# Reordering of the tile pipeline's tail on all three compute engines, with the last tile's pair features transposed and consumed in two stages

A Trainium2 kernel in raw Bass, reviewed for correctness before it was run.

## The reference

~~~python
import numpy as np
import jax
import jax.numpy as jnp
def _softmax(x, axis=-1):
    return jax.nn.softmax(x, axis=axis)
def _gelu(x):
    return jax.nn.gelu(x, approximate=True)
def _silu(x):
    return jax.nn.silu(x)
def _sigmoid(x):
    return jax.nn.sigmoid(x)
def _layernorm(x, axis=-1, eps=1e-05):
    m = jnp.mean(x, axis=axis, keepdims=True)
    v = jnp.var(x, axis=axis, keepdims=True)
    return (x - m) / jnp.sqrt(v + eps)
def _scatter_add(tgt, idx, src, axis=0):
    return tgt.at[idx].add(src)
def _segment_sum(src, seg, n):
    return jax.ops.segment_sum(src, seg, n)
kernel_name = 'mk_dlrm_tower_d1_rec_r8_9a555a'
def setup_inputs(seed: int=0):
    np.random.seed(seed)
    _w = jnp.asarray
    def _rec_inputs():
        import jax
        import jax.numpy as jnp
        _tk = jax.random.key(seed)
        ids = jnp.stack([jax.random.randint(jax.random.fold_in(_tk, 200 + f), (512,), 0, v, jnp.int32) for f, v in enumerate([125000, 1000, 12500, 12500, 1250, 1000, 1250, 12500, 1000, 1000, 1000, 1250, 1000, 1000, 1000, 12500, 1000, 12500, 1250, 1000, 1250, 12500, 12500, 1250, 1250, 1000])], axis=1)
        tbl_0 = 0.05 * jax.random.normal(jax.random.fold_in(_tk, 500 + 0), (125000, 128), jnp.float32)
        tbl_1 = 0.05 * jax.random.normal(jax.random.fold_in(_tk, 500 + 1), (1000, 128), jnp.float32)
        tbl_2 = 0.05 * jax.random.normal(jax.random.fold_in(_tk, 500 + 2), (12500, 128), jnp.float32)
        tbl_3 = 0.05 * jax.random.normal(jax.random.fold_in(_tk, 500 + 3), (12500, 128), jnp.float32)
        tbl_4 = 0.05 * jax.random.normal(jax.random.fold_in(_tk, 500 + 4), (1250, 128), jnp.float32)
        tbl_5 = 0.05 * jax.random.normal(jax.random.fold_in(_tk, 500 + 5), (1000, 128), jnp.float32)
        tbl_6 = 0.05 * jax.random.normal(jax.random.fold_in(_tk, 500 + 6), (1250, 128), jnp.float32)
        tbl_7 = 0.05 * jax.random.normal(jax.random.fold_in(_tk, 500 + 7), (12500, 128), jnp.float32)
        tbl_8 = 0.05 * jax.random.normal(jax.random.fold_in(_tk, 500 + 8), (1000, 128), jnp.float32)
        tbl_9 = 0.05 * jax.random.normal(jax.random.fold_in(_tk, 500 + 9), (1000, 128), jnp.float32)
        tbl_10 = 0.05 * jax.random.normal(jax.random.fold_in(_tk, 500 + 10), (1000, 128), jnp.float32)
        tbl_11 = 0.05 * jax.random.normal(jax.random.fold_in(_tk, 500 + 11), (1250, 128), jnp.float32)
        tbl_12 = 0.05 * jax.random.normal(jax.random.fold_in(_tk, 500 + 12), (1000, 128), jnp.float32)
        tbl_13 = 0.05 * jax.random.normal(jax.random.fold_in(_tk, 500 + 13), (1000, 128), jnp.float32)
        tbl_14 = 0.05 * jax.random.normal(jax.random.fold_in(_tk, 500 + 14), (1000, 128), jnp.float32)
        tbl_15 = 0.05 * jax.random.normal(jax.random.fold_in(_tk, 500 + 15), (12500, 128), jnp.float32)
        tbl_16 = 0.05 * jax.random.normal(jax.random.fold_in(_tk, 500 + 16), (1000, 128), jnp.float32)
        tbl_17 = 0.05 * jax.random.normal(jax.random.fold_in(_tk, 500 + 17), (12500, 128), jnp.float32)
        tbl_18 = 0.05 * jax.random.normal(jax.random.fold_in(_tk, 500 + 18), (1250, 128), jnp.float32)
        tbl_19 = 0.05 * jax.random.normal(jax.random.fold_in(_tk, 500 + 19), (1000, 128), jnp.float32)
        tbl_20 = 0.05 * jax.random.normal(jax.random.fold_in(_tk, 500 + 20), (1250, 128), jnp.float32)
        tbl_21 = 0.05 * jax.random.normal(jax.random.fold_in(_tk, 500 + 21), (12500, 128), jnp.float32)
        tbl_22 = 0.05 * jax.random.normal(jax.random.fold_in(_tk, 500 + 22), (12500, 128), jnp.float32)
        tbl_23 = 0.05 * jax.random.normal(jax.random.fold_in(_tk, 500 + 23), (1250, 128), jnp.float32)
        tbl_24 = 0.05 * jax.random.normal(jax.random.fold_in(_tk, 500 + 24), (1250, 128), jnp.float32)
        tbl_25 = 0.05 * jax.random.normal(jax.random.fold_in(_tk, 500 + 25), (1000, 128), jnp.float32)
        _rk = jax.random.fold_in(_tk, 7)
        r_dense_x = -0.000514642 + 1.00011 * jax.random.normal(jax.random.fold_in(_rk, 101), (512, 128), jnp.float32)
        W_top1 = 0.0456912 * jax.random.normal(jax.random.fold_in(_tk, 801), (479, 512), jnp.float32)
        W_top2 = 0.0441942 * jax.random.normal(jax.random.fold_in(_tk, 802), (512, 256), jnp.float32)
        W_top3 = 0.0625 * jax.random.normal(jax.random.fold_in(_tk, 803), (256, 1), jnp.float32)
        b_top1 = jnp.zeros((512,), jnp.float32)
        b_top2 = jnp.zeros((256,), jnp.float32)
        return (r_dense_x, ids, tbl_0, tbl_1, tbl_2, tbl_3, tbl_4, tbl_5, tbl_6, tbl_7, tbl_8, tbl_9, tbl_10, tbl_11, tbl_12, tbl_13, tbl_14, tbl_15, tbl_16, tbl_17, tbl_18, tbl_19, tbl_20, tbl_21, tbl_22, tbl_23, tbl_24, tbl_25, W_top1, b_top1, W_top2, b_top2, W_top3)
    r_dense_x, ids, tbl_0, tbl_1, tbl_2, tbl_3, tbl_4, tbl_5, tbl_6, tbl_7, tbl_8, tbl_9, tbl_10, tbl_11, tbl_12, tbl_13, tbl_14, tbl_15, tbl_16, tbl_17, tbl_18, tbl_19, tbl_20, tbl_21, tbl_22, tbl_23, tbl_24, tbl_25, W_top1, b_top1, W_top2, b_top2, W_top3 = _rec_inputs()
    def _L0_rec_setup():
        import jax, jax.numpy as jnp
        import numpy as np
        F = 26
        D = 128
        B = 2048
        _TRIU_I, _TRIU_J = np.triu_indices(F + 1, k=1)
        _TRIU_I = jnp.asarray(_TRIU_I)
        _TRIU_J = jnp.asarray(_TRIU_J)
        key = jax.random.key(seed)
        k1, k2 = jax.random.split(key)
        sparse_x = jax.random.normal(k1, (B, F, D), dtype=jnp.float32)
        dense_x = jax.random.normal(k2, (B, D), dtype=jnp.float32)
        return {'sparse_x': sparse_x, 'dense_x': dense_x}
    _L0_rec_all = _L0_rec_setup()
    _L0_rec_in = {k: v for k, v in _L0_rec_all.items() if k in ()}
    del _L0_rec_all
    return {'r_dense_x': r_dense_x, 'ids': ids, 'tbl_0': tbl_0, 'tbl_1': tbl_1, 'tbl_2': tbl_2, 'tbl_3': tbl_3, 'tbl_4': tbl_4, 'tbl_5': tbl_5, 'tbl_6': tbl_6, 'tbl_7': tbl_7, 'tbl_8': tbl_8, 'tbl_9': tbl_9, 'tbl_10': tbl_10, 'tbl_11': tbl_11, 'tbl_12': tbl_12, 'tbl_13': tbl_13, 'tbl_14': tbl_14, 'tbl_15': tbl_15, 'tbl_16': tbl_16, 'tbl_17': tbl_17, 'tbl_18': tbl_18, 'tbl_19': tbl_19, 'tbl_20': tbl_20, 'tbl_21': tbl_21, 'tbl_22': tbl_22, 'tbl_23': tbl_23, 'tbl_24': tbl_24, 'tbl_25': tbl_25, 'W_top1': W_top1, 'b_top1': b_top1, 'W_top2': W_top2, 'b_top2': b_top2, 'W_top3': W_top3}
def reference(r_dense_x, ids, tbl_0, tbl_1, tbl_2, tbl_3, tbl_4, tbl_5, tbl_6, tbl_7, tbl_8, tbl_9, tbl_10, tbl_11, tbl_12, tbl_13, tbl_14, tbl_15, tbl_16, tbl_17, tbl_18, tbl_19, tbl_20, tbl_21, tbl_22, tbl_23, tbl_24, tbl_25, W_top1, b_top1, W_top2, b_top2, W_top3):
    import jax
    import jax.numpy as jnp
    def _L0_rec_ref(sparse_x, dense_x):
        import jax, jax.numpy as jnp
        import numpy as np
        F = 26
        D = 128
        B = 2048
        _TRIU_I, _TRIU_J = np.triu_indices(F + 1, k=1)
        _TRIU_I = jnp.asarray(_TRIU_I)
        _TRIU_J = jnp.asarray(_TRIU_J)
        combined = jnp.concatenate([sparse_x, dense_x[:, None, :]], axis=1)
        interact = jnp.einsum('bfd,bgd->bfg', combined, combined)
        return interact[:, _TRIU_I, _TRIU_J]
    e = jnp.stack([tbl_0[ids[:, 0]], tbl_1[ids[:, 1]], tbl_2[ids[:, 2]], tbl_3[ids[:, 3]], tbl_4[ids[:, 4]], tbl_5[ids[:, 5]], tbl_6[ids[:, 6]], tbl_7[ids[:, 7]], tbl_8[ids[:, 8]], tbl_9[ids[:, 9]], tbl_10[ids[:, 10]], tbl_11[ids[:, 11]], tbl_12[ids[:, 12]], tbl_13[ids[:, 13]], tbl_14[ids[:, 14]], tbl_15[ids[:, 15]], tbl_16[ids[:, 16]], tbl_17[ids[:, 17]], tbl_18[ids[:, 18]], tbl_19[ids[:, 19]], tbl_20[ids[:, 20]], tbl_21[ids[:, 21]], tbl_22[ids[:, 22]], tbl_23[ids[:, 23]], tbl_24[ids[:, 24]], tbl_25[ids[:, 25]]], axis=1)
    z = _L0_rec_ref(e, r_dense_x)
    z = z.reshape(z.shape[0], -1)
    h = jnp.concatenate([z, r_dense_x], axis=1)
    h = jnp.maximum(h @ W_top1 + b_top1, 0.0)
    h = jnp.maximum(h @ W_top2 + b_top2, 0.0)
    y = h @ W_top3
    return y
_drawn_inputs = setup_inputs
def setup_inputs(seed=0):
    import zlib
    import numpy as np
    out = dict(_drawn_inputs(seed))
    spreads = {'b_top1': (0.0, 0.1), 'b_top2': (0.0, 0.1)}
    factors = {}
    for name, (base, spread) in spreads.items():
        noise = np.random.default_rng([zlib.crc32(name.encode()), seed]).standard_normal(out[name].shape)
        drawn = base * np.exp(spread * noise) if base else spread * noise
        out[name] = jnp.asarray(drawn.astype(out[name].dtype))
    for name, factor in factors.items():
        out[name] = (out[name] * factor).astype(out[name].dtype)
    return out
~~~

## The kernel before

This version passed the check below.

~~~python
from contextlib import ExitStack
import concourse.bass as bass
from concourse import mybir
P = 128
B = 512
D = 128
NTAB = 26
F = NTAB + 1
DENSE = NTAB
PAIRS = F * (F - 1) // 2
N1, N2 = 512, 256
TILES = B // P
S = 32
SLOTS = P // S
GW = SLOTS * F
GM = (SLOTS - 1) * S + F
QB = 4
GB = S // QB
BANK = 512
ZC = 3
ZK = PAIRS // ZC
C1, C2 = N1 // P, N2 // P
LOOKUP = [1, 5, 8, 9, 10, 12, 13]
NL = len(LOOKUP)
VOC = 1000
VC = 8
VK = VOC // VC
VM = VK // 16 * 16
VA = 2
VD = (VC - VA) // 2
RAW = 3
WARM = 10
ROWB = 3
GATHER = [f for f in range(NTAB) if f not in LOOKUP]
NGA = len(GATHER)
NG = -(-(NGA + 1) // 4)
_parts = [(NGA + 1) * _g // NG for _g in range(NG + 1)]
GROUPS = [([DENSE] + GATHER)[_parts[_g]:_parts[_g + 1]] for _g in range(NG)]
AFTER_TABLE = [[] if _k == 0 else [_k - 1] for _k in range(NL)]
BEFORE = sum(AFTER_TABLE, [])[-1] + 1
LATER = list(range(BEFORE, 2 * NG))
LATER_BANKS = [GB * (_k + 1) // (len(LATER) + 1) for _k in range(len(LATER))]
assert NG <= BEFORE
AHEAD = 2
APACK = 9
def runs(group):
    out = []
    for k, f in enumerate(group):
        if out and out[-1][1] + out[-1][2] == f:
            out[-1][2] += 1
        else:
            out.append([k, f, 1])
    return out
def build(nc, dense, ids, tables, W1, b1, W2, b2, W3, y):
    fp32 = mybir.dt.float32
    fp32r = mybir.dt.float32r
    u32 = mybir.dt.uint32
    i32 = mybir.dt.int32
    ALU = mybir.AluOpType
    ACT = mybir.ActivationFunctionType
    with ExitStack() as ctx:
        def sb(name, shape, dt=fp32):
            return ctx.enter_context(nc.sbuf_tensor(name, shape, dt))
        def ps(name, shape):
            return ctx.enter_context(nc.psum_tensor(name, shape, fp32))
        def sem(name):
            return ctx.enter_context(nc.semaphore(name))
        ids_sb = sb("ids_sb", [P, TILES, NTAB], i32)
        ids_r = sb("ids_r", [P, TILES, NTAB], fp32r)
        rows = sb("rows", [P, ROWB, NGA, D])
        dense_sb = sb("dense_sb", [P, TILES, D])
        ident = sb("ident", [P, P])
        ident_r = sb("ident_r", [P, P], fp32r)
        vnr_i = sb("vnr_i", [P, VC], i32)
        vnr = sb("vnr", [P, VC])
        table_raw = sb("table_raw", [VK, RAW, VC, D])
        table_hi = sb("table_hi", [VK, 2, VC, D], fp32r)
        table_lo = sb("table_lo", [VK, 2, VC, D], fp32r)
        onehot = sb("onehot", [VK, 2, VC, B], fp32r)
        featT = sb("featT", [P, TILES, S, SLOTS, S])
        denseT = sb("denseT", [P, TILES, P])
        gram = sb("gram", [P, 2, F, S])
        gramT = sb("gramT", [P, F, S])
        away = sb("away", [VK, 2, VA, B])
        z = sb("z", [P, 2, PAIRS])
        zT = sb("zT", [ZK, ZC, 2, P])
        w1z = sb("w1z", [ZK, ZC, N1])
        w1d = sb("w1d", [D, N1])
        w2 = sb("w2", [P, C1, N2])
        w3 = sb("w3", [P, C2])
        b1c = sb("b1c", [P, C1])
        b2c = sb("b2c", [P, C2])
        h1T = sb("h1T", [P, 2, C1, P])
        h2T = sb("h2T", [P, 2, C2, P])
        y_row = sb("y_row", [1, P, TILES])
        ps_tp = [ps(f"ps_tp{i}", [P, 4, P]) for i in range(2)]
        ps_gram = [ps(f"ps_gram{i}", [P, BANK]) for i in range(2)]
        ps_z = ps("ps_z", [P, BANK // P, P])
        ps_h1 = [ps(f"ps_h1{i}", [P, TILES, P]) for i in range(2)]
        ps_h2 = ps("ps_h2", [P, BANK // P, P])
        ids_in = sem("ids_in")
        dense_in = sem("dense_in")
        w1_in = sem("w1_in")
        w2_in = sem("w2_in")
        small_in = sem("small_in")
        raw_in = [sem(f"raw_in_{i}") for i in range(RAW)]
        ident_zero = sem("ident_zero")
        ident_ready = sem("ident_ready")
        vnr_ready = sem("vnr_ready")
        rows_in = [[sem(f"rows_in_{t}_{g}") for g in range(NG)] for t in range(TILES)]
        pad_ready = sem("pad_ready")
        rim_ready = sem("rim_ready")
        consts_ready = sem("consts_ready")
        hi_done = sem("hi_done")
        lo_done = sem("lo_done")
        ids_bc = sem("ids_bc")
        onehot_dve = sem("onehot_dve")
        away_done = sem("away_done")
        warm_done = sem("warm_done")
        onehot_act = sem("onehot_act")
        table_done = sem("table_done")
        table_used = sem("table_used")
        group_done = sem("group_done")
        group_used = sem("group_used")
        gram_done = sem("gram_done")
        gram_act = sem("gram_act")
        gram_dve = sem("gram_dve")
        gramT_done = sem("gramT_done")
        z_done = sem("z_done")
        z_act = sem("z_act")
        ztp_done = sem("ztp_done")
        zT_done = sem("zT_done")
        h1_done = sem("h1_done")
        h1_relu = sem("h1_relu")
        h2_done = sem("h2_done")
        h2_relu = sem("h2_relu")
        y_done = sem("y_done")
        y_copied = sem("y_copied")
        y_out = sem("y_out")
        block = ctx.enter_context(nc.Block())
        @block.sync
        def _(sp):
            def load_table(k):
                src = tables[LOOKUP[k]].rearrange("(k c) d -> k c d", c=VC)
                if k >= RAW:
                    sp.wait_ge(hi_done, k - RAW + 1)
                    sp.wait_ge(lo_done, k - RAW + 1)
                sp.dma_start(table_raw[0:VM, k % RAW], src[0:VM]).then_inc(raw_in[k % RAW], 16)
                sp.dma_start(table_raw[VM:VK, k % RAW], src[VM:VK]).then_inc(raw_in[k % RAW], 16)
            sp.dma_start(ids_sb[:, :, :], ids.rearrange("(p t) f -> p t f", t=TILES)).then_inc(ids_in, 16)
            for k in range(RAW):
                load_table(k)
            sp.dma_start(dense_sb[:, :, :], dense.rearrange("(p t) d -> p t d", t=TILES)).then_inc(dense_in, 16)
            for k in range(RAW, NL):
                load_table(k)
            sp.dma_start(w1z[:, :, :], W1[0:PAIRS, :].rearrange("(c k) n -> k c n", c=ZC)).then_inc(w1_in, 16)
            sp.dma_start(w1d[:, :], W1[PAIRS:PAIRS + D, :]).then_inc(w1_in, 16)
            sp.dma_start(w2[:, :, :], W2.rearrange("(c p) n -> p c n", p=P)).then_inc(w2_in, 16)
            with nc.allow_non_contiguous_dma(reason="three short vectors laid along the partitions"):
                sp.dma_start(b1c[:, :], b1.rearrange("(c p) -> p c", p=P)).then_inc(small_in, 16)
                sp.dma_start(b2c[:, :], b2.rearrange("(c p) -> p c", p=P)).then_inc(small_in, 16)
                sp.dma_start(w3[:, :], W3.rearrange("(c p) o -> p (c o)", p=P)).then_inc(small_in, 16)
            sp.wait_ge(y_copied, TILES)
            sp.dma_start(y.rearrange("(a b) o -> a (b o)", a=1), y_row[:, :, :].rearrange("a p t -> a (p t)")
                         ).then_inc(y_out, 16)
            sp.wait_ge(y_out, 16)
        @block.gpsimd
        def _(pool):
            nc.gpsimd.memset(ident[:, :], 0.0).then_inc(ident_zero, 1)
            nc.gpsimd.iota(vnr_i[:, :], pattern=[[1, VC]], base=0, channel_multiplier=VC).then_inc(vnr_ready, 1)
            pool.wait_ge(ident_zero, 1)
            nc.gpsimd.affine_select(out=ident[:, :], in_=ident[:, :], compare_op=ALU.not_equal, fill=1.0,
                                    base=0, pattern=[[-1, P]], channel_multiplier=1).then_inc(ident_ready, 1)
            pool.wait_ge(ident_ready, 1)
            nc.gpsimd.memset(gram[P - S:P, :, :, :], 0.0).then_inc(rim_ready, 1)
            pool.wait_ge(ids_in, 16)
            group_of = {f: g for g, group in enumerate(GROUPS) for f in group}
            for t in range(TILES):
                if t >= ROWB:
                    pool.wait_ge(group_done, NG * (t - ROWB + 1))
                for n, f in enumerate(GATHER):
                    pool.indirect_dma_start(
                        out=rows[:, t % ROWB, n, :], out_offset=None, in_=tables[f],
                        in_offset=bass.IndirectOffsetOnAxis(ap=ids_sb[:, t, f:f + 1].bitcast(u32), axis=0),
                    ).then_inc(rows_in[t][group_of[f]], 16)
        @block.tensor
        def _(pe):
            def broadcast_ids(k):
                f = LOOKUP[k]
                for t in range(TILES):
                    last = nc.tensor.matmul(ps_h1[k % 2][:, t, :], ids_r[:, t, f:f + 1].broadcast_to([P, P]),
                                            ident_r[:, :], start=True, stop=True)
                last.then_inc(ids_bc, 1)
            def lookup(k):
                if k >= 2:
                    pe.wait_ge(table_used, k - 1)
                pe.wait_ge(hi_done, k + 1)
                pe.wait_ge(lo_done, k + 1)
                for c in range(VC):
                    if c in (0, VD):
                        pe.wait_ge(onehot_dve, 2 * k + c // VD + 1)
                    if c == VD and k + 2 < NL:
                        pe.wait_ge(away_done, VA * (k + 1))
                        broadcast_ids(k + 2)
                    if c >= 2 * VD:
                        pe.wait_ge(onehot_act, VA * k + c - 2 * VD + 1)
                    for part in (table_hi, table_lo):
                        last = nc.tensor.matmul(ps_gram[k % 2][:, :], part[:, k % 2, c, :], onehot[:, k % 2, c, :],
                                                start=c == 0 and part is table_hi,
                                                stop=c == VC - 1 and part is table_lo)
                last.then_inc(table_done, 1)
            def transpose_group(n):
                t, g = n // NG, n % NG
                if n >= 2:
                    pe.wait_ge(group_used, n - 1)
                pe.wait_ge(rows_in[t][g], 16 * len([f for f in GROUPS[g] if f != DENSE]))
                for k, f in enumerate(GROUPS[g]):
                    if f == DENSE and t == 0:
                        pe.wait_ge(dense_in, 16)
                    src = dense_sb[:, t, :] if f == DENSE else rows[:, t % ROWB, GATHER.index(f), :]
                    last = nc.tensor.transpose(ps_tp[n % 2][:, k, :], src, ident[:, :])
                last.then_inc(group_done, 1)
            def gram_banks(t, banks):
                if banks[0] == 0:
                    pe.wait_ge(group_used, NG * (t + 1))
                    pe.wait_ge(table_used, NL)
                    if t == 0:
                        pe.wait_ge(pad_ready, 2)
                for g in banks:
                    n = t * GB + g
                    if n >= 2:
                        pe.wait_ge(gram_act, n - 1)
                        pe.wait_ge(gram_dve, n - 1)
                    for k in range(QB):
                        q = g * QB + k
                        last = nc.tensor.matmul(ps_gram[n % 2][0:GM, k * GW:(k + 1) * GW],
                                                featT[:, t, q, :, :].rearrange("d s f -> d (s f)")[:, 0:GM],
                                                featT[:, t, q, :, 0:F], start=True, stop=True)
                    last.then_inc(gram_done, 1)
            def transpose_z(t):
                if t == TILES - 1:
                    pe.wait_ge(z_act, APACK)
                pe.wait_ge(z_done, (F - 1) * (t + 1) - (APACK if t == TILES - 1 else 0))
                if t >= 1:
                    pe.wait_ge(zT_done, t)
                for c in range(ZC):
                    last = nc.tensor.transpose(ps_z[0:ZK, c, :], z[:, t % 2, c * ZK:(c + 1) * ZK], ident[:, :])
                last.then_inc(ztp_done, 1)
            def layer1_dense(t, half):
                if t == 0:
                    pe.wait_ge(w1_in, 32)
                else:
                    pe.wait_ge(h1_relu, C1 * (t - 1) + C1 // 2 * (half + 1))
                for n in range(C1 // 2):
                    m = slice((half * C1 // 2 + n) * P, (half * C1 // 2 + n + 1) * P)
                    nc.tensor.matmul(ps_h1[half][:, n, :], w1d[:, m], denseT[:, t, :], start=n == 0, stop=False)
            def layer1_pairs(t, half):
                pe.wait_ge(zT_done, t + 1)
                for n in range(C1 // 2):
                    m = slice((half * C1 // 2 + n) * P, (half * C1 // 2 + n + 1) * P)
                    for c in range(ZC):
                        last = nc.tensor.matmul(ps_h1[half][:, n, :], w1z[:, c, m], zT[:, c, t % 2, :],
                                                start=False, stop=n == C1 // 2 - 1 and c == ZC - 1)
                last.then_inc(h1_done, 1)
            def layer2(t):
                if t == 0:
                    pe.wait_ge(w2_in, 16)
                else:
                    pe.wait_ge(y_copied, t)
                for c in range(C1):
                    pe.wait_ge(h1_relu, C1 * t + c + 1)
                    for n in range(C2):
                        last = nc.tensor.matmul(ps_h2[:, n, :], w2[:, c, n * P:(n + 1) * P], h1T[:, t % 2, c, :],
                                                start=c == 0 and n == 0, stop=c == C1 - 1 and n == C2 - 1)
                last.then_inc(h2_done, 1)
            def layer3(t):
                pe.wait_ge(h2_relu, C2 * (t + 1))
                if t == 0:
                    pe.wait_ge(small_in, 48)
                for c in range(C2):
                    last = nc.tensor.matmul(ps_h2[0:1, C2, :], w3[:, c:c + 1], h2T[:, t % 2, c, :],
                                            start=c == 0, stop=c == C2 - 1)
                last.then_inc(y_done, 1)
            pe.wait_ge(consts_ready, 3)
            broadcast_ids(0)
            broadcast_ids(1)
            for _ in range(WARM):
                nc.tensor.matmul(ps_z[:, :, :], ident_r[:, :],
                                 ident_r[:, :].rearrange("k (o p) -> k o p", o=1).broadcast_to([P, BANK // P, P]),
                                 start=True, stop=True)
            pe.wait_ge(ident_ready, 1)
            for k in range(NL):
                lookup(k)
                for n in AFTER_TABLE[k]:
                    transpose_group(n)
            at = 0
            for bank, n in zip(LATER_BANKS, LATER):
                gram_banks(0, range(at, bank))
                transpose_group(n)
                at = bank
            gram_banks(0, range(at, GB))
            gram_banks(1, range(0, 4))
            transpose_group(2 * NG)
            gram_banks(1, range(4, GB))
            transpose_z(0)
            transpose_group(2 * NG + 1)
            for t in range(2, TILES):
                for half in range(2):
                    layer1_dense(t - 2, half)
                    layer1_pairs(t - 2, half)
                    transpose_group(NG * t + AHEAD + half)
                layer2(t - 2)
                transpose_z(t - 1)
                if t == TILES - 1:
                    layer1_dense(t - 1, 0)
                    layer1_pairs(t - 1, 0)
                transpose_group(NG * t + NG - 1)
                layer3(t - 2)
                gram_banks(t, range(0, 4))
                if t < TILES - 1:
                    transpose_group(NG * (t + 1))
                gram_banks(t, range(4, GB))
                if t < TILES - 1:
                    transpose_group(NG * (t + 1) + 1)
            t = TILES - 1
            layer1_dense(t - 1, 1)
            layer1_pairs(t - 1, 1)
            layer2(t - 1)
            transpose_z(t)
            for half in range(2):
                layer1_dense(t, half)
            for half in range(2):
                layer1_pairs(t, half)
            layer3(t - 1)
            layer2(t)
            layer3(t)
        @block.scalar
        def _(act):
            def split_hi(k):
                act.wait_ge(raw_in[k % RAW], 32 * (k // RAW + 1))
                if k >= 2:
                    act.wait_ge(table_done, k - 1)
                nc.scalar.copy(table_hi[:, k % 2], table_raw[:, k % RAW]).then_inc(hi_done, 1)
            def write_away(k):
                act.wait_ge(ids_bc, k + 1)
                if k >= 2:
                    act.wait_ge(onehot_act, VA * (k - 1))
                for a in range(VA):
                    nc.scalar.activation(away[:, k % 2, a, :], ps_h1[k % 2][0:VK, :, :].rearrange("k t p -> k (t p)"),
                                         ACT.Abs, scale=-1.0, bias=vnr[0:VK, VC - VA + a:VC - VA + a + 1]
                                         ).then_inc(away_done, 1)
            def write_onehot(k):
                if k >= 2:
                    act.wait_ge(table_done, k - 1)
                for a in range(VA):
                    act.wait_ge(away_done, VA * k + a + 1)
                    nc.scalar.activation(onehot[:, k % 2, VC - VA + a, :], away[:, k % 2, a, :], ACT.Relu, scale=-1.0,
                                         bias=1.0).then_inc(onehot_act, 1)
            def copy_table(k):
                f = LOOKUP[k]
                act.wait_ge(table_done, k + 1)
                nc.scalar.copy(featT[:, :, :, :, f].rearrange("d t q s -> d t s q"),
                               ps_gram[k % 2][:, :].rearrange("d (t s q) -> d t s q", t=TILES, q=S)
                               ).then_inc(table_used, 1)
            def copy_group(n):
                t, g = n // NG, n % NG
                act.wait_ge(group_done, n + 1)
                if DENSE in GROUPS[g]:
                    nc.scalar.copy(denseT[:, t, :], ps_tp[n % 2][:, GROUPS[g].index(DENSE), :])
                for k, f, m in runs(GROUPS[g]):
                    last = nc.scalar.copy(featT[:, t, :, :, f:f + m].rearrange("d q s f -> d f s q"),
                                          ps_tp[n % 2][:, k:k + m, :].rearrange("d f (s q) -> d f s q", q=S))
                last.then_inc(group_used, 1)
            def copy_gram(t, banks):
                if t >= 2:
                    act.wait_ge(gramT_done, t - 1)
                for g in banks:
                    n = t * GB + g
                    act.wait_ge(gram_done, n + 1)
                    for s in (0, 1):
                        src = ps_gram[n % 2][s * S:(s + 1) * S, 0:QB * GW].rearrange(
                            "i (q s j) -> i s j q", q=QB, s=SLOTS)[:, s]
                        last = nc.scalar.copy(gram[s * S:(s + 1) * S, t % 2, :, g * QB:(g + 1) * QB], src)
                    last.then_inc(gram_act, 1)
            def pack_pairs(t, features):
                act.wait_ge(gramT_done, t + 1)
                act.wait_ge(ztp_done, t - 1)
                for j in features:
                    at = j * (2 * F - j - 1) // 2
                    nc.scalar.copy(z[:, t % 2, at:at + F - 1 - j], gramT[:, j, j + 1:F]).then_inc(z_act, 1)
            def relu1(t, half):
                if t == 0:
                    act.wait_ge(small_in, 48)
                act.wait_ge(h1_done, 2 * t + half + 1)
                for n in range(half * C1 // 2, (half + 1) * C1 // 2):
                    nc.scalar.activation(h1T[:, t % 2, n, :], ps_h1[n // 2][:, n % 2, :], ACT.Relu,
                                         bias=b1c[:, n:n + 1]).then_inc(h1_relu, 1)
            def relu2(t):
                act.wait_ge(h2_done, t + 1)
                for n in range(C2):
                    nc.scalar.activation(h2T[:, t % 2, n, :], ps_h2[:, n, :], ACT.Relu,
                                         bias=b2c[:, n:n + 1]).then_inc(h2_relu, 1)
            act.wait_ge(consts_ready, 1)
            nc.scalar.activation(away[:, 0, 0, 0:VC], vnr[0:VK, :], ACT.Abs).then_inc(warm_done, 1)
            act.wait_ge(warm_done, 1)
            act.wait_ge(pad_ready, 1)
            nc.scalar.copy(featT[:, TILES // 2:TILES, :, 0:SLOTS - 1, F:S],
                           featT[:, 0:TILES // 2, :, 0:SLOTS - 1, F:S]).then_inc(pad_ready, 1)
            act.wait_ge(consts_ready, 3)
            write_away(0)
            split_hi(0)
            write_onehot(0)
            write_away(1)
            split_hi(1)
            for k in range(1, NL):
                write_onehot(k)
                if k + 1 < NL:
                    write_away(k + 1)
                    split_hi(k + 1)
                copy_table(k - 1)
                for n in AFTER_TABLE[k - 1]:
                    copy_group(n)
            copy_table(NL - 1)
            for n in AFTER_TABLE[NL - 1]:
                copy_group(n)
            at = 0
            for bank, n in zip(LATER_BANKS, LATER):
                copy_gram(0, range(at, bank))
                copy_group(n)
                at = bank
            copy_gram(0, range(at, GB))
            copy_gram(1, range(0, 4))
            copy_group(2 * NG)
            copy_gram(1, range(4, GB))
            copy_group(2 * NG + 1)
            for t in range(2, TILES):
                for half in range(2):
                    relu1(t - 2, half)
                    copy_group(NG * t + AHEAD + half)
                relu2(t - 2)
                if t == TILES - 1:
                    relu1(t - 1, 0)
                copy_group(NG * t + NG - 1)
                copy_gram(t, range(0, 4))
                if t < TILES - 1:
                    copy_group(NG * (t + 1))
                copy_gram(t, range(4, GB))
                if t < TILES - 1:
                    copy_group(NG * (t + 1) + 1)
            t = TILES - 1
            relu1(t - 1, 1)
            pack_pairs(t, range(APACK))
            relu2(t - 1)
            relu1(t, 0)
            relu1(t, 1)
            relu2(t)
        @block.vector
        def _(dve):
            def split_lo(k):
                dve.wait_ge(hi_done, k + 1)
                if k >= 2:
                    dve.wait_ge(table_done, k - 1)
                nc.vector.tensor_tensor(table_lo[:, k % 2], table_raw[:, k % RAW], table_hi[:, k % 2].bitcast(fp32),
                                        ALU.subtract).then_inc(lo_done, 1)
            def write_onehot(k, starts):
                dve.wait_ge(away_done, VA * (k + 1))
                if k >= 2:
                    dve.wait_ge(table_done, k - 1)
                for c in starts:
                    nc.vector.tensor_tensor(
                        onehot[:, k % 2, c:c + VD, :],
                        ps_h1[k % 2][0:VK, :, :].rearrange("k t (o p) -> k o (t p)", o=1).broadcast_to([VK, VD, B]),
                        vnr[0:VK, c:c + VD].rearrange("k (c o) -> k c o", o=1).broadcast_to([VK, VD, B]),
                        ALU.is_equal).then_inc(onehot_dve, 1)
            def copy_gram(t, banks):
                for g in banks:
                    n = t * GB + g
                    dve.wait_ge(gram_done, n + 1)
                    if g == 0 and t >= 2:
                        dve.wait_ge(gramT_done, t - 1)
                    if n == 0:
                        dve.wait_ge(rim_ready, 1)
                    for s in (2, 3):
                        rows_of = slice(s * S, min((s + 1) * S, GM))
                        src = ps_gram[n % 2][rows_of, 0:QB * GW].rearrange(
                            "i (q s j) -> i s j q", q=QB, s=SLOTS)[:, s]
                        last = nc.vector.tensor_copy(gram[rows_of, t % 2, :, g * QB:(g + 1) * QB], src)
                    last.then_inc(gram_dve, 1)
            def transpose_gram(t):
                dve.wait_ge(gram_act, (t + 1) * GB)
                dve.wait_ge(gram_dve, (t + 1) * GB)
                if t >= 1:
                    dve.wait_ge(z_done, (F - 1) * t)
                nc.vector.transpose(gramT[:, :, :].rearrange("b j i -> b (j i)"),
                                    gram[:, t % 2, :, :].rearrange("p j q -> p (j q)")).then_inc(gramT_done, 1)
            def pack_pairs(t, features):
                dve.wait_ge(gramT_done, t + 1)
                if t >= 2:
                    dve.wait_ge(ztp_done, t - 1)
                for j in features:
                    at = j * (2 * F - j - 1) // 2
                    nc.vector.tensor_copy(z[:, t % 2, at:at + F - 1 - j], gramT[:, j, j + 1:F]).then_inc(z_done, 1)
            def copy_zT(t):
                dve.wait_ge(ztp_done, t + 1)
                if t >= 2:
                    dve.wait_ge(h1_done, 2 * (t - 1))
                nc.vector.tensor_copy(zT[:, :, t % 2, :], ps_z[0:ZK, 0:ZC, :]).then_inc(zT_done, 1)
            def copy_y(t):
                dve.wait_ge(y_done, t + 1)
                nc.vector.tensor_copy(y_row[:, :, t], ps_h2[0:1, C2, :]).then_inc(y_copied, 1)
            dve.wait_ge(vnr_ready, 1)
            nc.vector.tensor_copy(vnr[:, :], vnr_i[:, :]).then_inc(consts_ready, 1)
            dve.wait_ge(ident_ready, 1)
            nc.vector.tensor_copy(ident_r[:, :], ident[:, :]).then_inc(consts_ready, 1)
            nc.vector.memset(featT[:, 0:TILES // 2, :, 0:SLOTS - 1, F:S], 0.0).then_inc(pad_ready, 1)
            dve.wait_ge(ids_in, 16)
            nc.vector.tensor_copy(ids_r[:, :, :], ids_sb[:, :, :]).then_inc(consts_ready, 1)
            dve.wait_ge(consts_ready, 3)
            write_onehot(0, [0])
            split_lo(0)
            write_onehot(0, [VD])
            for k in range(1, NL):
                write_onehot(k, [0])
                split_lo(k)
                write_onehot(k, [VD])
            copy_gram(0, range(GB))
            transpose_gram(0)
            copy_gram(1, range(0, 2))
            pack_pairs(0, range(0, 8))
            copy_gram(1, range(2, 3))
            pack_pairs(0, range(8, 17))
            copy_gram(1, range(3, 4))
            pack_pairs(0, range(17, F - 1))
            copy_gram(1, range(4, GB))
            copy_zT(0)
            transpose_gram(1)
            pack_pairs(1, range(F - 1))
            for t in range(2, TILES):
                copy_zT(t - 1)
                copy_gram(t, range(0, 2))
                copy_y(t - 2)
                copy_gram(t, range(2, GB))
                transpose_gram(t)
                pack_pairs(t, range(F - 1) if t < TILES - 1 else range(APACK, F - 1))
            copy_zT(TILES - 1)
            copy_y(TILES - 2)
            copy_y(TILES - 1)
_INS = ["r_dense_x", "ids"] + [f"tbl_{i}" for i in range(NTAB)] + ["W_top1", "b_top1", "W_top2", "b_top2", "W_top3"]
def kernel(**inputs):
    import numpy as _np
    import concourse.bacc as _bacc
    from concourse import mybir as _mybir
    from concourse.bass_utils import run_bass_kernel_spmd as _run
    nc = _bacc.Bacc("TRN2", target_bir_lowering=False, num_devices=1)
    arrays, aps = {}, []
    for name in _INS:
        a = _np.ascontiguousarray(inputs[name])
        arrays[f"in_{name}"] = a
        aps.append(nc.dram_tensor(f"in_{name}", a.shape, _mybir.dt.from_np(a.dtype), kind="ExternalInput").ap())
    y = nc.dram_tensor("out_y", (B, 1), _mybir.dt.float32, kind="ExternalOutput").ap()
    dense, ids = aps[0:2]
    W1, b1, W2, b2, W3 = aps[2 + NTAB:]
    build(nc, dense, ids, aps[2:2 + NTAB], W1, b1, W2, b2, W3, y)
    r = _run(nc, [arrays], core_ids=[0])
    return r.results[0]["out_y"]
~~~

## The change

The change shortens the tail after the last batch tile. The Scalar engine packs just enough features (`APACK` now derived from `ZK`) to fill the first 117-column chunk of `z`. That chunk is transposed into a free `ps_tp` bank and copied by the Scalar engine while the Vector engine may still be packing the rest, and is multiplied into layer 1 after PE has transposed the other chunks. Tile 2's layers 1 to 3 move ahead of or into tile 3's Gram phase, so that only tile 3's own layers remain at the end.

~~~diff
--- before.py
+++ after.py
@@ -41,9 +41,9 @@
 LATER = list(range(BEFORE, 2 * NG))
 LATER_BANKS = [GB * (_k + 1) // (len(LATER) + 1) for _k in range(len(LATER))]
 assert NG <= BEFORE
 AHEAD = 2
-APACK = 9
+APACK = next(_n for _n in range(F) if _n * (2 * F - _n - 1) // 2 >= ZK)
 def runs(group):
     out = []
     for k, f in enumerate(group):
         if out and out[-1][1] + out[-1][2] == f:
@@ -129,8 +129,10 @@
         z_done = sem("z_done")
         z_act = sem("z_act")
         ztp_done = sem("ztp_done")
         zT_done = sem("zT_done")
+        ztp_first = sem("ztp_first")
+        zT_first = sem("zT_first")
         h1_done = sem("h1_done")
         h1_relu = sem("h1_relu")
         h2_done = sem("h2_done")
         h2_relu = sem("h2_relu")
@@ -237,25 +239,47 @@
                                                 featT[:, t, q, :, :].rearrange("d s f -> d (s f)")[:, 0:GM],
                                                 featT[:, t, q, :, 0:F], start=True, stop=True)
                     last.then_inc(gram_done, 1)
             def transpose_z(t):
-                if t == TILES - 1:
-                    pe.wait_ge(z_act, APACK)
-                pe.wait_ge(z_done, (F - 1) * (t + 1) - (APACK if t == TILES - 1 else 0))
+                pe.wait_ge(z_done, (F - 1) * (t + 1))
                 if t >= 1:
                     pe.wait_ge(zT_done, t)
                 for c in range(ZC):
                     last = nc.tensor.transpose(ps_z[0:ZK, c, :], z[:, t % 2, c * ZK:(c + 1) * ZK], ident[:, :])
                 last.then_inc(ztp_done, 1)
+            def transpose_last_z():
+                t = TILES - 1
+                pe.wait_ge(z_act, APACK)
+                nc.tensor.transpose(ps_tp[0][0:ZK, 0, :], z[:, t % 2, 0:ZK], ident[:, :]).then_inc(ztp_first, 1)
+                pe.wait_ge(z_done, (F - 1) * (t + 1) - APACK)
+                pe.wait_ge(zT_done, t)
+                for c in range(1, ZC):
+                    last = nc.tensor.transpose(ps_z[0:ZK, c, :], z[:, t % 2, c * ZK:(c + 1) * ZK], ident[:, :])
+                last.then_inc(ztp_done, 1)
+            def layer1_last_pairs():
+                t = TILES - 1
+                for c in range(ZC):
+                    if c == 0:
+                        pe.wait_ge(zT_first, 1)
+                    if c == 1:
+                        pe.wait_ge(zT_done, t + 1)
+                    for half in range(2):
+                        for n in range(C1 // 2):
+                            m = slice((half * C1 // 2 + n) * P, (half * C1 // 2 + n + 1) * P)
+                            last = nc.tensor.matmul(ps_h1[half][:, n, :], w1z[:, c, m], zT[:, c, t % 2, :],
+                                                    start=False, stop=n == C1 // 2 - 1 and c == ZC - 1)
+                        if c == ZC - 1:
+                            last.then_inc(h1_done, 1)
             def layer1_dense(t, half):
                 if t == 0:
                     pe.wait_ge(w1_in, 32)
                 else:
                     pe.wait_ge(h1_relu, C1 * (t - 1) + C1 // 2 * (half + 1))
                 for n in range(C1 // 2):
                     m = slice((half * C1 // 2 + n) * P, (half * C1 // 2 + n + 1) * P)
                     nc.tensor.matmul(ps_h1[half][:, n, :], w1d[:, m], denseT[:, t, :], start=n == 0, stop=False)
-            def layer1_pairs(t, half):
+            def layer1(t, half):
+                layer1_dense(t, half)
                 pe.wait_ge(zT_done, t + 1)
                 for n in range(C1 // 2):
                     m = slice((half * C1 // 2 + n) * P, (half * C1 // 2 + n + 1) * P)
                     for c in range(ZC):
@@ -305,34 +329,33 @@
             transpose_z(0)
             transpose_group(2 * NG + 1)
             for t in range(2, TILES):
                 for half in range(2):
-                    layer1_dense(t - 2, half)
-                    layer1_pairs(t - 2, half)
-                    transpose_group(NG * t + AHEAD + half)
+                    layer1(t - 2, half)
+                transpose_group(NG * t + AHEAD)
+                transpose_z(t - 1)
                 layer2(t - 2)
-                transpose_z(t - 1)
                 if t == TILES - 1:
-                    layer1_dense(t - 1, 0)
-                    layer1_pairs(t - 1, 0)
+                    layer1(t - 1, 0)
+                transpose_group(NG * t + AHEAD + 1)
+                layer3(t - 2)
+                if t == TILES - 1:
+                    layer1(t - 1, 1)
+                    layer2(t - 1)
                 transpose_group(NG * t + NG - 1)
-                layer3(t - 2)
                 gram_banks(t, range(0, 4))
                 if t < TILES - 1:
                     transpose_group(NG * (t + 1))
+                else:
+                    layer3(t - 1)
                 gram_banks(t, range(4, GB))
                 if t < TILES - 1:
                     transpose_group(NG * (t + 1) + 1)
             t = TILES - 1
-            layer1_dense(t - 1, 1)
-            layer1_pairs(t - 1, 1)
-            layer2(t - 1)
-            transpose_z(t)
             for half in range(2):
                 layer1_dense(t, half)
-            for half in range(2):
-                layer1_pairs(t, half)
-            layer3(t - 1)
+            transpose_last_z()
+            layer1_last_pairs()
             layer2(t)
             layer3(t)
         @block.scalar
         def _(act):
@@ -435,23 +458,28 @@
             copy_group(2 * NG + 1)
             for t in range(2, TILES):
                 for half in range(2):
                     relu1(t - 2, half)
-                    copy_group(NG * t + AHEAD + half)
+                copy_group(NG * t + AHEAD)
                 relu2(t - 2)
                 if t == TILES - 1:
                     relu1(t - 1, 0)
+                copy_group(NG * t + AHEAD + 1)
+                if t == TILES - 1:
+                    relu1(t - 1, 1)
+                    relu2(t - 1)
                 copy_group(NG * t + NG - 1)
                 copy_gram(t, range(0, 4))
                 if t < TILES - 1:
                     copy_group(NG * (t + 1))
                 copy_gram(t, range(4, GB))
                 if t < TILES - 1:
                     copy_group(NG * (t + 1) + 1)
             t = TILES - 1
-            relu1(t - 1, 1)
             pack_pairs(t, range(APACK))
-            relu2(t - 1)
+            act.wait_ge(ztp_first, 1)
+            act.wait_ge(h1_done, 2 * (t - 1))
+            nc.scalar.copy(zT[:, 0, t % 2, :], ps_tp[0][0:ZK, 0, :]).then_inc(zT_first, 1)
             relu1(t, 0)
             relu1(t, 1)
             relu2(t)
         @block.vector
@@ -503,9 +531,10 @@
             def copy_zT(t):
                 dve.wait_ge(ztp_done, t + 1)
                 if t >= 2:
                     dve.wait_ge(h1_done, 2 * (t - 1))
-                nc.vector.tensor_copy(zT[:, :, t % 2, :], ps_z[0:ZK, 0:ZC, :]).then_inc(zT_done, 1)
+                c = 1 if t == TILES - 1 else 0
+                nc.vector.tensor_copy(zT[:, c:ZC, t % 2, :], ps_z[0:ZK, c:ZC, :]).then_inc(zT_done, 1)
             def copy_y(t):
                 dve.wait_ge(y_done, t + 1)
                 nc.vector.tensor_copy(y_row[:, :, t], ps_h2[0:1, C2, :]).then_inc(y_copied, 1)
             dve.wait_ge(vnr_ready, 1)
@@ -536,15 +565,16 @@
             transpose_gram(1)
             pack_pairs(1, range(F - 1))
             for t in range(2, TILES):
                 copy_zT(t - 1)
-                copy_gram(t, range(0, 2))
                 copy_y(t - 2)
-                copy_gram(t, range(2, GB))
+                copy_gram(t, range(0, 5))
+                if t == TILES - 1:
+                    copy_y(t - 1)
+                copy_gram(t, range(5, GB))
                 transpose_gram(t)
                 pack_pairs(t, range(F - 1) if t < TILES - 1 else range(APACK, F - 1))
             copy_zT(TILES - 1)
-            copy_y(TILES - 2)
             copy_y(TILES - 1)
 _INS = ["r_dense_x", "ids"] + [f"tbl_{i}" for i in range(NTAB)] + ["W_top1", "b_top1", "W_top2", "b_top2", "W_top3"]
 def kernel(**inputs):
     import numpy as _np
~~~

## The check

The check is the build for the chip, then a run in the instruction-level simulator with its race detector on. The run must end, and the outputs must be finite and agree with the reference within bounds. The ways it can end:

A. it passes
B. a data race: two accesses to the same memory (SBUF, PSUM or DRAM) that nothing orders, a PSUM bank conflict among them
C. a semaphore race: a wait that different increments can meet, or an increment or clear that is not ordered with a wait and can change what the wait sees
D. deadlock or hang: instructions wait on each other for ever, whether the build finds the cycle, the simulator stops, or the run times out
E. NaN or inf turns up in an output or on the way
F. wrong values: finite, but they differ from the reference by more than the check allows
G. a read of memory that was never written or still holds another tile's data, or an access out of bounds
H. the build refuses the kernel: no space, an operand or instruction that the hardware rules do not allow, or a check of the builder such as low-precision accumulation
I. the chip stops the program with an error

## The review, before the run

**Constants.** F=27, ZK=117, ZC=3, NG=5, GB=8. `APACK` is the first n with n(53−n)/2 ≥ 117. n=4 gives 98 and n=5 gives 120, so APACK=5. Scalar writes z columns 0..119 and Vector writes 120..350. The early transpose reads 0..116, all Scalar's. Chunk 1 reads 117..233, whose first three columns are covered by the earlier `pe.wait_ge(z_act, APACK)`.

**The split last tile deserves the least trust.**
- `ps_tp[0]` was last written by group 18. PE passed `pe.wait_ge(group_used, NG * (t + 1))` = 20 in `gram_banks(3, …)`, so every `copy_group` has finished before the early transpose.
- Scalar reads `ps_tp[0]` only after `ztp_first`. PE meanwhile writes `ps_z`, a different bank.
- The target `zT[:, 0, 1, :]` was last read by tile 1's layer 1. `act.wait_ge(h1_done, 2 * (t - 1))` = 4 is both halves of tile 1. It also orders this write after Vector's `copy_zT(1)`, since PE waited for `zT_done` 2 there.
- Vector's `copy_zT(3)` writes only chunks 1 and 2, disjoint from Scalar's chunk 0. PE waits `zT_first` before c=0 and `zT_done` 4 before c=1.
- The `z_done` total is 26·3 + 21 = 99, equal to `(F - 1) * (t + 1) - APACK`.
- `ps_z` is reused after `zT_done` 3.

**Layer 1 accumulation, tile 3.** `layer1_dense` clears each `ps_h1` bank once, at n=0. Its n=1 matmul finds clear bits and overwrites. The pairs accumulate with `start=False`. Transposes in between use other banks. `h1_done` rises once per half at c=2, to 7 and 8, which are `relu1(3, 0)`'s and `relu1(3, 1)`'s waits. Reading `ps_h1[0]` while PE finishes `ps_h1[1]` touches separate banks.

**Walk of t=3.**
- PE: layer1(1,·) sets h1_done 3 and 4. Group 17 needs group_used 16. transpose_z(2) needs z_done 78. layer2(1) needs y_copied 1 and h1_relu 8. layer1(2,0) needs zT_done 3. Group 18 needs group_used 17. layer3(1) needs h2_relu 4. layer1(2,1) needs h1_relu 8. layer2(2) needs y_copied 2 and h1_relu 12. Group 19 follows.
- Scalar follows the same order: relu1(1,·), group 17, relu2(1), relu1(2,0), group 18, relu1(2,1), relu2(2), group 19, Gram copies. Every wait names work PE issues earlier, except the Gram copies' wait for `gramT_done` 2, which Vector's `transpose_gram(1)` meets before its loop.
- Vector: `copy_zT(2)` then `copy_y(1)` needs y_done 2, which PE reaches without any later Vector work. Banks n=24..28 follow, then `copy_y(2)` needs y_done 3. `layer3(2)` sits before bank 28 on PE, so there is no cycle. PE's bank 30 needs gram_dve 29, which comes before `copy_y(2)`.

**Walk of t=2.** `copy_y(0)` now precedes all Gram copies. PE issues `layer3(0)` before `gram_banks(2, …)`, and its h2_relu 2 comes from Scalar before any Gram wait. transpose_z(1) needs z_done 52, complete from tile 1. Closed.

**Buffers reused.**
- `ps_h2`: `layer2(t)` waits for `y_copied` t, and `layer3` waits for both ReLUs. The `copy_y` order 0,1,2,3 keeps the counts exact; SP waits for 4.
- `h1T` slots: relu1(2) follows h2_done 1, and relu1(3) follows h2_done 2.
- `h2T`: relu2(2) and relu2(3) follow layer 2 matmuls that waited for the earlier `y_copied`.
- `gram`, `gramT` and `z` keep their waits. The `g == 0` wait still runs in `copy_gram(t, range(0, 5))`.
- Groups still run 0..19 in order on both engines, so the `group_used` arithmetic holds.

**Other checks.** Both new semaphores have one incrementing engine and one wait value. Eight PSUM banks remain in use, and SBUF is unchanged. The early transpose is 128×117 to 117×128, the shape used before. No `layer1_pairs` call remains. The pair sums keep their chunk order, so numerics match.

Chances: A 94, B 2, C 1, D 1, E 0.3, F 0.7, G 0.3, H 0.6, I 0.1.

Forecast: A

## The result

The version passed the check.

## An earlier try

An earlier version of this change deadlocked:

~~~text
DeadlockException: Deadlock detected!
simulate(): machine quiescent with 8 timeline(s) still parked — deadlock:
  core 0 I-1271: parked on SemWait { wait: SyncWait { sync_type: semaphore, id: 157, ant_name: Some("h2_done"), wait_mode: sem_ge_imm, wait_value: Some(3), wait_reg: None }, receive_overhead_ns: 8 }
  core 0 I-1272: parked on DeviceAcquire { device: Engine { engine: Activation, component: WAIT_STAGE }, role: OTHER, parts: DeviceParts { mask: 65535, mode: 0 } }
  core 0 I-1274: parked on DeviceAcquire { device: Engine { engine: Activation, component: WAIT_STAGE }, role: OTHER, parts: DeviceParts { mask: 65535, mode: 0 } }
  core 0 I-1276: parked on DeviceAcquire { device: Engine { engine: Activation, component: WAIT_STAGE }, role: OTHER, parts: DeviceParts { mask: 65535, mode: 0 } }
  core 0 I-1566: parked on SemWait { wait: SyncWait { sync_type: semaphore, id: 145, ant_name: Some("gram_done"), wait_mode: sem_ge_imm, wait_value: Some(25), wait_reg: None }, receive_overhead_ns: 11 }
[cut]
~~~

From that version to this one:

~~~diff
--- before.py
+++ after.py
@@ -566,12 +566,11 @@
             pack_pairs(1, range(F - 1))
             for t in range(2, TILES):
                 copy_zT(t - 1)
-                copy_gram(t, range(0, 2))
                 copy_y(t - 2)
-                copy_gram(t, range(2, 4 + t // 2))
+                copy_gram(t, range(0, 5))
                 if t == TILES - 1:
                     copy_y(t - 1)
-                copy_gram(t, range(4 + t // 2, GB))
+                copy_gram(t, range(5, GB))
                 transpose_gram(t)
                 pack_pairs(t, range(F - 1) if t < TILES - 1 else range(APACK, F - 1))
             copy_zT(TILES - 1)
~~~

## Which parts matter

Each of these was run through the same check:

- the change without its part at lines 443 to 453 (from `copy_group(NG * t + NG - 1)`) of the kernel before: deadlocked ("DeadlockException: Deadlock detected! / simulate(): machine quiescent with 17 timeline(s) still parked — deadlock: /   core 0 I-1216: parked on SemWait { wait: SyncWait { sync_type: semaphore, id: 145, ant_name: Some("gram_done"), wait_mode: sem_ge_imm, wait_value: Some(17), wait_reg: None }, receive_overhead_ns: 8 }")

## Why

**Tile 2's second layer now stands before tile 3's Gram phase.** In the loop trip with t=3, PE issues `layer1(t - 1, 1)`, `layer2(t - 1)`, group 19 and then `gram_banks(t, range(0, 4))`. `layer2(2)` begins with `pe.wait_ge(y_copied, t)`, which is 2. The second increment comes from Vector's `copy_y(1)`, so `copy_y(1)` must not sit behind any Gram bank of tile 3 on Vector.

In this version Vector runs `copy_zT(t - 1)`, `copy_y(t - 2)`, `copy_gram(t, range(0, 5))`. `copy_y(1)` needs only `y_done` 2 from `layer3(1)`, which PE issues before `layer2(2)`. No cycle closes.

The earlier try decides this point. It differed only in Vector's loop, and `4 + t // 2` is 5 for both t=2 and t=3. The effective difference is that `copy_gram(t, range(0, 2))` stood before `copy_y(t - 2)`.

- On Vector, bank n=24 waits for `gram_done` 25 and stands ahead of `copy_y(1)`.
- On PE, `layer2(2)` waits for `y_copied` 2 and stands ahead of bank 24.
- Each engine thus holds what the other waits for.
- On Scalar, `relu2(2)` waits for `h2_done` 3.

The tool printed waits on `gram_done` 25 and `h2_done` 3, which are these values. PE's wait is not in the printed part of the log and follows from the code. The same Vector order was harmless at t=2, because `layer2(0)` waits for `w2_in`. It was also harmless in the kernel before, where `layer2(2)` came after all of tile 3's Gram banks.

**The second mid-loop `copy_y` has slack.** `copy_y(2)` follows bank 28 on Vector and needs `y_done` 3. PE issues `layer3(t - 1)` before bank 28. PE's bank 30 waits for `gram_dve` 29, which Vector reaches before `copy_y(2)`.

**Group copies must match on PE and Scalar.** The half loop no longer copies a group, so `copy_group(NG * t + AHEAD)` and `copy_group(NG * t + AHEAD + 1)` must both appear. The run without the Scalar part from line 443 on deadlocked. Read from the hunk, that version never copies group 13 in trip t=2. Scalar copies groups 0 to 12 and 14, which makes 14 increments, and goes on to wait for `gram_done` 17 at bank n=16. PE, standing before bank 16, waits in `gram_banks(2, …)` for `group_used` 15. The printed wait on `gram_done` 17 fits. That run stopped at tile 2, so it says nothing about the rest of the removed part.

**The last tile's first chunk is ordered by counts.** Five features fill 26+25+24+23+22 = 120 columns, and the early transpose reads 117, all after `pe.wait_ge(z_act, APACK)`. With four features only 98 would be covered, and the transpose would read columns that Vector writes, before PE has waited for `z_done` (not run).

The target `ps_tp[0]` is free because PE waited for `group_used` 20 in `gram_banks(3, …)`. Transposing into `ps_z` instead would put Scalar's read and PE's writes of chunks 1 and 2 in one bank unless a further wait kept them apart (not run).

`zT[:, 0, 1, :]` is protected by `act.wait_ge(h1_done, 2 * (t - 1))`, which is 4, the end of tile 1's layer 1. Vector starts at `c = 1` for the last tile, so it does not overwrite Scalar's chunk.

**Each sum keeps its order.** In each tile every `ps_h1` bank is started once by `layer1_dense`, and the pairs use `start=False` in chunk order 0, 1, 2. `h1_done` reaches 7 and 8.

The runs fix the two control-flow points. The split of the last tile is supported by the passing run and the code, with no run of the change that leaves that split out and reaches tile 3.

## On a chip

No chip run is shown. The layer-1 accumulation relies on a start in one matmul clearing the bits of the whole bank, so that the n=1 dense matmul overwrites; the Trainium skill's "PSUM — Partial Sum Buffer" reports this as measured on trn2. Whether the reordering shortens the tail on hardware is shown by nothing here.

## The review in hindsight

The forecast was right. The deciding step was the walk of t=3: "`copy_zT(2)` then `copy_y(1)` needs y_done 2, which PE reaches without any later Vector work." Together with "layer2(2) needs y_copied 2", this is the exact edge on which the earlier try deadlocked.

The line "Groups still run 0..19 in order on both engines" covers the other failure shown, where the missing copy of group 13 starves `group_used`.

The `APACK` sum and the choice of bank for the early transpose were worked out with numbers and agree with the code. The review named the split last tile as the place deserving the least trust. The only failures shown came from queue order and group counts instead, though the review walked those as well.

## What to carry to other kernels

When work on one engine is moved ahead of a phase, list the waits inside the moved work and find the increments that meet them on the other engines. None of those increments may stand behind a wait for the phase that was jumped. An order that was safe before the move, or in another loop trip, may close a cycle in the trip where the moved work appears. When a call is lifted out of an inner loop, count its instances again on both the producing and the consuming engine.
